# A change to a kernel

A Trainium2 kernel in raw Bass. Each change is traced through the code before it is run; then its result is given, and at the end why.

## The inputs

From the reference program:

~~~python
kernel_name = 'mk_hybrid_d1_jaxref_r8_a42d21'
~~~

The reference program's inputs, by name, type and shape:

~~~text
L0_attn_a_u: float32 [16, 256, 128]
L0_attn_a_W_in: float32 [548, 128]
L0_attn_a_conv_w: float32 [288, 1, 4]
L0_attn_a_conv_b: float32 [288]
L0_attn_a_dt_bias: float32 [4]
L0_attn_a_A_log: float32 [4]
L0_attn_a_D: float32 [4]
L0_attn_a_norm_w: float32 [256]
L0_attn_a_W_out: float32 [128, 256]
L0_attn_b_Win: float32 [512, 128]
L0_attn_b_A_log: float32 [256, 16]
L0_attn_b_WB: float32 [16, 128]
L0_attn_b_WC: float32 [16, 128]
L0_attn_b_Wdt: float32 [256, 128]
L0_attn_b_bdt: float32 [256]
L0_attn_b_dt_bias: float32 [256]
L0_attn_b_gamma: float32 [256]
L0_attn_b_beta: float32 [256]
L0_attn_b_Wout: float32 [128, 256]
L0_ffn_wqkv: float32 [2, 128, 1536]
L0_ffn_q_scale: float32 [2, 64]
L0_ffn_k_scale: float32 [2, 64]
L0_ffn_wo: float32 [2, 512, 128]
L0_ffn_ln_g: float32 [2, 128]
L0_ffn_ln_b: float32 [2, 128]
L0_ffn_w1: float32 [2, 128, 682]
L0_ffn_b1: float32 [2, 682]
L0_ffn_w2: float32 [2, 341, 128]
L0_ffn_b2: float32 [2, 128]
~~~

## The kernel

This version passes the check below. Parts that the changes do not touch are left out, as marked.

~~~python
import numpy as np
import concourse.bass as bass
from concourse import mybir
from contextlib import ExitStack
D, SEQ, BATCH = 128, 256, 16
NT = 2 * SEQ
PAIRS = BATCH // 2
NTOK = BATCH * SEQ
HEADS, DH, WINDOW, DEPTH = 8, 64, 64, 2
INNER = HEADS * DH
HID = 341
HID_TILES = [(0, 128), (128, 128), (256, HID - 256)]
DI = 256
NS = 16
SSD_HEADS = 4
CONV = 4
MASKED = -1e30
# ... lines 18 to 20 left out
LN_UNSCALE = 16 * float(np.log(2.0))
NORM_CLIP = 1e12
EPS = 1e-5
def layout(sizes):
    at, out = 0, {}
    for name, n in sizes:
        out[name] = (at, n)
# ... lines 28 to 35 stand in the diff
REST, N_REST = layout(
    [("rotary", 2 * 4 * DH)]
# ... lines 38 to 44 stand in the diff
    ctx = ExitStack()
    with ctx:
        def sb(name, shape, dt=f32):
            return ctx.enter_context(nc.sbuf_tensor(name, shape, dt))
        def sem(name):
            return ctx.enter_context(nc.semaphore(name))
        X = sb("X", [128, NTOK])
        first = sb("first", [128, N_FIRST])
        rest = sb("rest", [128, N_REST])
        tabs16 = sb("tabs16", [128, N_BF], bf16)
        def F(name, a=0, b=None, p=128):
            at, n = FIRST[name]
            return first[0:p, at + a:at + (n if b is None else b)]
        def W(name, a=0, b=None, p0=0, p=128):
            at, n = REST[name]
            return rest[p0:p, at + a:at + (n if b is None else b)]
        def T16(name, a=0, b=None, p=128):
            at, n = BF[name]
            return tabs16[0:p, at + a:at + (n if b is None else b)]
# ... lines 64 to 66 left out
        def shared(phase, shape):
            at = used.get(phase, 0)
            n = int(np.prod(shape[1:]))
            used[phase] = at + n
            assert used[phase] <= ARENA
            a = arena[0:shape[0], at:at + n]
            if len(shape) == 3:
                a = a.rearrange("p (a b) -> p a b", a=shape[1])
            if len(shape) == 4:
                a = a.rearrange("p (a b c) -> p a b c", a=shape[1], b=shape[2])
            return a
        psum = ctx.enter_context(nc.psum_tensor("psum", [128, 8, 512], f32))
        bank = [psum[:, k, :] for k in range(8)]
        STAT = bank[7]
        XC = sb("XC", [128, NT])
        CEN = sb("CEN", [128, NT])
        LSQ = sb("LSQ", [128, NT])
        LLOG = LRS = LSQ
        LRS2 = sb("LRS2", [128, NT])
        CEN2 = sb("CEN2", [128, NT])
        LSQ2 = sb("LSQ2", [128, NT])
# ... lines 88 to 92 left out
        ln_log = sem("ln_log")
        ln_rs = sem("ln_rs")
        ln_out = sem("ln_out")
        def pair(t):
            return t[:, :].rearrange("p (b t) -> p b t", b=2)
# ... lines 98 to 104 stand in the diff
        dt_bias_b = sb("dt_bias_b", [128, 2])
        out_bias_b = sb("out_bias_b", [128, 1])
        tab = sb("tab", [128, DEPTH, 2, 4, DH])
        b1f = sb("b1f", [128, DEPTH, 6])
        in_first = sem("in_first")
        in_x = sem("in_x")
        in_rest = sem("in_rest")
        pre_a = sem("pre_a")
# ... lines 113 to 119 stand in the diff
        used["mamba"] = used["ssd"]
        ZA = [ZS, shared("ssd", [128, 2, NT])]
        XA = [shared("ssd", [128, 2, NT]) for _ in range(2)]
        BA = [shared("ssd", [NS, NT]) for _ in range(2)]
        CA = [shared("ssd", [NS, NT]) for _ in range(2)]
# ... lines 125 to 132 stand in the diff
        a_dt = sem("a_dt")
        a_act = sem("a_act")
        a_sp = sem("a_sp")
        a_spd = sem("a_spd")
        a_adt1 = sem("a_adt1")
        a_adt = sem("a_adt")
# ... lines 139 to 144 stand in the diff
        a_mm = sem("a_mm")
        a_y = sem("a_y")
        a_yd = sem("a_yd")
        a_yg = sem("a_yg")
        a_ysq = sem("a_ysq")
# ... lines 150 to 156 left out
        R = shared("layers", [128, NTOK])
        QKT = [shared("layers", [128, 8, NT]) for _ in range(2)]
        VT = [shared("layers", [128, 4, INNER]) for _ in range(2)]
        OT = shared("layers", [128, 4, NT])
        HA = sb("HA", [128, NT])
# ... lines 162 to 174 left out
        GE = shared("layers", [128, 3, NT])
        S_BANK, P_BANK, O_BANK = (0, 1), 2, 4
        QK_BANK = (5, 6)
# ... lines 178 to 280 left out
        class Slot:
            def __init__(self, eng, ph, i, j, last=None):
                self.eng, self.ph, self.i, self.j = eng, ph, i, j
                last = j if last is None else last
# ... lines 285 to 291 left out
            def side(self, m=0):
# ... lines 293 to 296 left out
            def tokens(self, m):
                at = (self.j + m) % PAIRS * NT
                return bass.ds(self.i * (2 * NT) + at, NT) if self.looped else slice(at, at + NT)
            def wait_ge(self, semaphore, per, n, slot=0):
                self.count(semaphore, 2 * per, per * (SLOTS * self.ph + self.j + slot) + n)
# ... lines 302 to 326 left out
        class Turn:
# ... lines 328 to 333 left out
            def wait_ge(self, semaphore, per, n, pair=0):
                const = per * (self.j + pair) + n
                if self.looped:
                    assert const > 0
                    self.eng.wait_ge(semaphore, self.i * (2 * per) + const)
                elif const > 0:
                    self.eng.wait_ge(semaphore, const)
            def tokens(self, m):
                at = (self.j + m) * NT
# ... lines 343 to 368 left out
        def _(pool):
            pool.wait_ge(in_first, 32)
            def pool_heads(t):
                if not t.states:
                    return
                t.wait_ge(a_adt, 1, 1)
                for q in range(8):
# ... lines 376 to 385 stand in the diff
                    return
                for n in range(8):
                    part = n % 2
                    k.wait_ge(f_prod, 8, n + 1, slot=1)
                    nc.gpsimd.tensor_tensor(CQ[:, part, :], CQ[:, part, :], SQN[:, part, :], ALU.add).then_inc(f_rope, 1)
                    k.wait_ge(f_rope, 8, n + 1, slot=1)
                    k.wait_ge(f_sc, 8, n + 1, slot=1)
                    heads = CQ[:, part, :].rearrange("p (h d) -> p h d", d=DH)
                    nc.gpsimd.tensor_tensor(heads, heads, SC[:, part, :].unsqueeze(2).to_broadcast([128, HEADS, DH]),
                                            ALU.mult).then_inc(f_qk, 1)
# ... lines 396 to 399 left out
            def pool_turn(t):
                for k in range(STEPS):
                    if t.states:
# ... lines 403 to 406 left out
                        nc.gpsimd.tensor_tensor(WU[:, k % DEEP, :], RG[:, k % DEEP, :], U[t.j % 2][:, k % 2, :],
                                                ALU.mult).then_inc(m_wu, 1)
# ... lines 409 to 414 left out
                    if k == 22:
                        t.wait_ge(m_l1p, 1, 1, pair=1)
                        t.wait_ge(m_max, 2, 2, pair=1)
                        nc.gpsimd.tensor_tensor(LV[:, :, :], LV[:, :, :], PV[:, :, :], ALU.add).then_inc(m_dt, 1)
                    if k == 26:
# ... lines 420 to 422 left out
                        nc.gpsimd.tensor_tensor(U[(t.j + 1) % 2][:, :, :], LV[:, :, :], XI[:, :, :], ALU.mult).then_inc(m_u, 1)
# ... lines 424 to 427 left out
        def _(pe):
            mm = nc.tensor.matmul
            pe.wait_ge(in_first, 32)
            pe.wait_ge(pre_a, 1)
# ... lines 432 to 449 stand in the diff
                t.wait_ge(a_mm, 8, q + 1)
                if q == 0:
                    t.wait_ge(a_xt, 4, 4)
# ... lines 453 to 466 stand in the diff
                    t.wait_ge(a_xt, 4, 4)
                    mm(X_BANK[1], F("mean128"), XC[:, :], start=True, stop=True).then_inc(ln_mean, 1)
                elif h == 3:
                    t.wait_ge(ln_sq, 1, 1, pair=1)
                    mm(X_BANK[1], F("mean128"), LSQ[:, :], start=True, stop=True).then_inc(ln_var, 1)
                elif h == 6:
# ... lines 473 to 499 stand in the diff
                    for tt in (2 * part, 2 * part + 1):
                        for k in range(2):
                            at = 256 * (tt % 2) + 128 * k
                            last = nc.tensor.transpose(X_BANK[part][:, at:at + 128],
                                                       XA[(t.j + 1) % 2][:, k, 128 * tt:128 * tt + 128], F("ident"))
                    last.then_inc(a_xtp, 1)
            def a_pe_ending(t, h):
                if h in (3, 4):
                    half = h - 3
# ... lines 509 to 514 stand in the diff
                elif h in (8, 9):
                    half = h - 8
                    t.wait_ge(a_yn, 2, half + 1, pair=-1)
                    t.wait_ge(a_log, 1, 1, pair=-1)
                    last = mm(STAT, F("a_wout", 128 * half, 128 * half + 128), Y[:, half, :], start=half == 0, stop=half == 1)
                    if half:
                        last.then_inc(a_out, 1)
            def a_pe_turn(t):
                for h in range(16):
                    if t.states and h % 2 == 0:
# ... lines 525 to 531 stand in the diff
                    if t.before:
                        a_pe_ending(t, h)
                    if t.after:
                        a_pe_beginning(t, h)
                    if t.states and h % 2 and h >= 3:
# ... lines 537 to 542 left out
            for l in range(DEPTH):
                for g in range(2):
                    for m, (at, size) in enumerate(HID_TILES):
                        mm(bank[0][0:size, 8 * l + 3 * g + m:8 * l + 3 * g + m + 1],
                           W(f"w1{l}", HID * g + at, HID * g + at + size), W(f"lb{l}"), start=True, stop=True)
            for k in range(2):
                last = mm(bank[0][:, 16:17], W("b_wout", 128 * k, 128 * k + 128), W("b_beta", k, k + 1),
                          start=k == 0, stop=k == 1)
            last.then_inc(pre_ps, 1)
            pe.wait_ge(pre_b, 1)
            def scores(k, m, u):
# ... lines 554 to 556 left out
                s, rows = bank[S_BANK[u % 2]], slice(64 * (h % 2), 64 * (h % 2) + 64)
# ... lines 558 to 563 left out
            def flip(k, m, u):
                k.wait_ge(f_p, 16, u + 1, slot=m)
                k.wait_ge(f_pta if u % 2 else f_ptd, 8, (u + 1) // 2, slot=m)
                for c in range(3):
                    last = nc.tensor.transpose(bank[P_BANK][:, 128 * c:128 * c + 128],
                                               P[:, u % 2, 128 * c:128 * c + 128], F("ident"))
                last.then_inc(f_ptp, 1)
# ... lines 571 to 582 left out
            def out_projection(k, half):
# ... lines 584 to 588 left out
                for j in (2 * half, 2 * half + 1):
                    last = mm(STAT, W(f"wo{l}", 128 * j, 128 * j + 128), OT[:, j, :], start=j == 0, stop=j == 3)
                if half:
                    last.then_inc(f_at, 1)
            def inner_mean(k):
                k.wait_ge(inner.ready, 1, 1, slot=-1)
                mm(STAT, F("mean128"), HF[:, :], start=True, stop=True).then_inc(inner.mean, 1)
            def inner_var(k):
                k.wait_ge(inner.sq, 1, 1, slot=-1)
                mm(STAT, F("mean128"), LSQ[:, :], start=True, stop=True).then_inc(inner.var, 1)
            def hidden(k, half, m, done):
                at, size = HID_TILES[m]
# ... lines 601 to 619 left out
            def down_projection(k, m):
                size = HID_TILES[m][1]
                k.wait_ge(f_ga, 3, max(m, 1) + 1, slot=-1)
                last = mm(STAT, W(f"w2{k.layer(-1)}", 128 * m, 128 * m + 128, p=size), GE[0:size, m, :],
                          start=m == 0, stop=m == 2)
                if m == 2:
                    last.then_inc(f_ff, 1)
            def outer_mean(k):
# ... lines 628 to 631 left out
                mm(STAT, F("mean128"), XC[:, :], start=True, stop=True).then_inc(outer.mean, 1)
            def outer_var(k):
                k.wait_pair(outer.sq, 2)
                mm(STAT, F("mean128"), LSQ2[:, :], start=True, stop=True).then_inc(outer.var, 1)
            def project(k, m, n):
                tt, part = divmod(n, 2)
# ... lines 638 to 649 left out
            def to_features(k, m, n):
                part = n % 2
                k.wait_ge(f_qk, 8, n + 1, slot=m)
                for c in range(4):
                    last = nc.tensor.transpose(bank[QK_BANK[part]][:, 128 * c:128 * c + 128],
# ... lines 655 to 707 left out
            def half_sum(k, weight, source, done):
                last = mm(STAT, weight(k), source[:, k, :], start=k == 0, stop=k == 1)
                if k:
                    last.then_inc(done, 1)
# ... lines 712 to 725 left out
            def pe_beginning(t, k):
                if k == 1:
                    t.wait_ge(m_in, 1, 1, pair=1)
                    t.wait_ge(m_zs, 2, 2)
                    mm(SIDE, F("mean128"), XC[:, :], start=True, stop=True).then_inc(ln_mean, 1)
                elif k == 6:
                    pe_wait_ln(t, ln_sq)
                    mm(SIDE, F("mean128"), LSQ[:, :], start=True, stop=True).then_inc(ln_var, 1)
                elif k in (13, 14):
                    half = k - 13
                    if half == 0:
                        pe_wait_ln(t, ln_out)
# ... lines 738 to 758 left out
            def pe_turn(t):
# ... lines 760 to 764 left out
                for k in range(STEPS):
# ... lines 766 to 774 left out
                    if t.states:
# ... lines 776 to 778 left out
                        mm(ACC_BANK[k % 2], F("ident"), PC[:, k % DEEP, :], start=k < 2, stop=k >= STEPS - 2).then_inc(m_acc, 1)
# ... lines 780 to 782 left out
        def _(act):
# ... lines 784 to 787 left out
            A(a_exp[:, :], F("a_alog"), ACT.Exp).then_inc(pre_aexp, 1)
            act.wait_ge(pre_a, 1)
            def a_act_ending(t, h):
# ... lines 791 to 794 left out
                elif h == 6:
                    t.wait_ge(a_ms, 1, 1, pair=-1)
                    A(LRS2[:, :], STAT, ACT.Ln, bias=eps_col[:, :]).then_inc(a_log, 1)
                    t.wait_ge(a_log, 1, 1, pair=-1)
                    A(LRS2[:, :], LRS2[:, :], ACT.Exp, scale=-0.5).then_inc(a_rs, 1)
            def a_act_beginning(t, h):
                side = (t.j + 1) % 2
                if h == 2:
                    t.wait_ge(ln_cen, 1, 1, pair=1)
                    A(LSQ[:, :], CEN[:, :], ACT.Square).then_inc(ln_sq, 1)
                elif h == 4:
                    t.wait_ge(ln_var, 1, 1, pair=1)
                    A(LLOG[:, :], X_BANK[1], ACT.Ln, bias=eps_col[:, :]).then_inc(ln_log, 1)
                    t.wait_ge(ln_log, 1, 1, pair=1)
                    A(LRS[:, :], LLOG[:, :], ACT.Exp, scale=-0.5).then_inc(ln_rs, 1)
                elif h == 8:
                    t.wait_ge(a_spd, 2, 1, pair=1)
                    A(sp[:, 1, :], sp[:, 0, :], ACT.Abs).then_inc(a_sp, 1)
                    t.wait_ge(a_sp, 3, 1, pair=1)
                    A(sp[:, 2, :], sp[:, 1, :], ACT.Exp, scale=-1.0).then_inc(a_sp, 1)
                elif h == 10:
# ... lines 816 to 829 stand in the diff
                    nc.scalar.preload_act_table_set(EXP_LN)
            def a_act_turn(t):
# ... lines 832 to 840 stand in the diff
                        a_act_beginning(t, h)
            nc.scalar.preload_act_table_set(EXP_LN)
            pairs(act, a_act_turn)
            act.wait_ge(pre_b, 1)
            def exponentials(k, m, u):
# ... lines 846 to 848 left out
                A(P[:, u % 2, 64:256], s[:, 0:192], ACT.Exp, bias=NB[:, u % 2, 0:1], accum_out=LS[:, u % 2, 0:1])
                A(P[:, u % 2, 256:384], s[:, 256:384], ACT.Exp, bias=NB[:, u % 2, 1:2],
                  accum_out=LS[:, u % 2, 1:2]).then_inc(f_exp, 1)
            def flipped_act(k, m, u):
                k.wait_ge(f_ptp, 16, u + 1, slot=m)
                k.wait_ge(f_pv, 16, u - 1, slot=m)
                A(PT[:, 0, :], bank[P_BANK][:, 0:384], ACT.Copy).then_inc(f_pta, 1)
            def output(k, m, u):
# ... lines 857 to 860 left out
                A(OT[:, j, SEQ * b:SEQ * b + SEQ], bank[O_BANK][:, 0:256], ACT.Copy).then_inc(f_oe, 1)
# ... lines 862 to 864 left out
            def inverse_root(norm, wait, variance, root):
                wait(norm.var)
                A(root, variance, ACT.Ln, bias=eps_col[:, :]).then_inc(norm.log, 1)
                wait(norm.log)
                A(root, root, ACT.Exp, scale=-0.5).then_inc(norm.rs, 1)
            def gelus(k):
                for m, (at, size) in enumerate(HID_TILES):
                    k.wait_ge(f_g, 3, m + 1, slot=-1)
                    A(GE[0:size, m, :], HID_BANK[1][m][0:size, :], ACT.Gelu,
                      bias=b1f[0:size, k.layer(-1), 3 + m:4 + m]).then_inc(f_ge, 1)
# ... lines 875 to 879 left out
            def values(k, tt):
                k.wait_ge(f_vp, 4, tt + 1, slot=1)
                A(VT[k.side(1)][:, tt, :], V_BANK, ACT.Copy).then_inc(f_v, 1)
            def norms(k, m, n):
                k.wait_ge(f_ss, 8, n + 1, slot=m)
                A(SL[:, n % 2, :], SS[:, n % 2, :], ACT.Ln, bias=floor_col[:, :], scale=SS_SCALE).then_inc(f_sl, 1)
                k.wait_ge(f_sl, 8, n + 1, slot=m)
                A(SR[:, n % 2, :], SL[:, n % 2, :], ACT.Exp, bias=unscale_col[:, :], scale=-0.5).then_inc(f_sr, 1)
            def features(k, m, n):
                tt, part = divmod(n, 2)
                k.wait_ge(f_xp, 8, n + 1, slot=m)
                A(QKT[k.side(m)][:, 4 * part:4 * part + 4, 128 * tt:128 * tt + 128],
                  bank[QK_BANK[part]].rearrange("p (c t) -> p c t", t=128), ACT.Copy).then_inc(f_qkt, 1)
# ... lines 893 to 930 left out
            def act_ending(t, k):
# ... lines 932 to 935 left out
                elif k == 14:
                    t.wait_ge(m_var, 1, 1, pair=-1)
                    A(LRS2[:, :], STAT, ACT.Ln, bias=eps_col[:, :]).then_inc(m_log, 1)
                    t.wait_ge(m_log, 1, 1, pair=-1)
                    A(LRS2[:, :], LRS2[:, :], ACT.Exp, scale=-0.5).then_inc(m_rs, 1)
            def act_beginning(t, k):
                if k == 7:
                    t.wait_ge(ln_cen, 1, LN_M + 1, pair=1)
                    A(LSQ[:, :], CEN[:, :], ACT.Square).then_inc(ln_sq, 1)
                elif k == 14:
                    t.wait_ge(ln_var, 1, LN_M + 1, pair=1)
                    A(LLOG[:, :], SIDE, ACT.Ln, bias=eps_col[:, :]).then_inc(ln_log, 1)
                    t.wait_ge(ln_log, 1, LN_M + 1, pair=1)
                    A(LRS[:, :], LLOG[:, :], ACT.Exp, scale=-0.5).then_inc(ln_rs, 1)
                elif k == 18:
# ... lines 951 to 953 left out
                    for half in range(2):
                        t.wait_ge(m_vp, 2, half + 1, pair=1)
                        A(AV[:, half, :], (SIDE, STAT)[half], ACT.Abs, bias=dt_bias_b[:, half:half + 1]).then_inc(m_abs, 1)
                    t.wait_ge(m_abs, 2, 2, pair=1)
                    A(AV[:, :, :], AV[:, :, :], ACT.Exp, scale=-1.0).then_inc(m_exp, 1)
# ... lines 959 to 961 left out
                elif k in (22, 24):
                    half = (k - 22) // 2
                    t.wait_ge(m_xp, 2, half + 1, pair=1)
                    A(XI[:, half, :], SIDE, ACT.Copy).then_inc(m_xi, 1)
                elif k == 26:
                    t.wait_ge(m_bp, 1, 1, pair=1)
                    t.wait_ge(m_bc, NS, NS, pair=-1)
                    A(BS[(t.j + 1) % 2][0:32, :], SIDE[0:32, :], ACT.Copy).then_inc(m_bs, 1)
                elif k in (28, 30):
                    part = (k - 26) // 2
                    t.wait_ge(m_bd, 2, part, pair=1)
                    A(BS[(t.j + 1) % 2][32 * part:32 * part + 32, :], BR[32 * part:32 * part + 32, :],
                      ACT.Copy).then_inc(m_bs, 1)
# ... lines 975 to 983 left out
            def act_turn(t):
                for k in range(STEPS):
                    if t.states:
# ... lines 987 to 991 left out
                        A(RG[:, k % DEEP, :], d, ACT.Sigmoid, bias=sg_bias[:, c:c + 1], scale=-1.0).then_inc(m_rg, 1)
                        t.wait_ge(m_hs, 2 * STEPS, 2 * (k + 1 - DEEP))
                        A(AB[:, k % DEEP, :], d, ACT.Tanh, bias=th_bias[:, c:c + 1], scale=-0.5).then_inc(m_ab, 1)
# ... lines 995 to 1005 left out
        @block.vector
        def _(dve):
            v = nc.vector
            TT, TS, STT = v.tensor_tensor, v.tensor_scalar, v.scalar_tensor_tensor
# ... lines 1010 to 1025 stand in the diff
            last.then_inc(pre_a, 1)
            dve.wait_ge(in_x, 16)
            dve.wait_ge(pre_a, 1)
            def a_dve_ending(t, h):
                if h == 0:
                    t.wait_ge(a_y, 8, 8, pair=-1)
                    for k in range(2):
                        STT(Y[:, k, :], XA[(t.j - 1) % 2][:, k, :], F("a_d", k, k + 1), Y_BANK[k], ALU.mult, ALU.add).then_inc(a_yd, 1)
                elif h == 1:
                    for k in range(2):
                        t.wait_ge(a_yd, 2, k + 1, pair=-1)
                        TT(Y[:, k, :], Y[:, k, :], ZA[(t.j - 1) % 2][:, k, :], ALU.mult).then_inc(a_yg, 1)
                elif h == 7:
                    t.wait_ge(a_rs, 1, 1, pair=-1)
                    for k in range(2):
                        t.wait_ge(a_yg, 2, k + 1, pair=-1)
                        TT(Y[:, k, :], Y[:, k, :], LRS2[:, :], ALU.mult).then_inc(a_yn, 1)
                elif h == 10:
# ... lines 1044 to 1049 stand in the diff
                    t.wait_ge(ln_cen, 1, 1)
                    TS(XC[:, :], X[:, t.tokens(1)], 1.0, None, ALU.mult).then_inc(ln_in, 1)
                elif h == 1:
                    t.wait_ge(ln_mean, 1, 1, pair=1)
                    t.wait_ge(ln_in, 1, 1, pair=1)
                    TT(CEN[:, :], XC[:, :], X_BANK[1], ALU.subtract).then_inc(ln_cen, 1)
                elif h == 5:
# ... lines 1057 to 1066 stand in the diff
                elif h == 11:
                    t.wait_ge(a_spd, 2, 2, pair=1)
                    STT(sp[:, 5, :], sp[:, 3, :], -1.0, sp[:, 2, :], ALU.add, ALU.subtract).then_inc(a_adt1, 1)
                    t.wait_ge(a_adt1, 3, 1, pair=1)
                    t.wait_ge(a_sp, 3, 3, pair=1)
                    TT(sp[:, 6, :], sp[:, 4, :], sp[:, 5, :], ALU.subtract).then_inc(a_adt1, 1)
                    t.wait_ge(a_adt1, 3, 2, pair=1)
                    STT(sp[:, 7, :], sp[:, 0, :], 0.0, sp[:, 6, :], ALU.max, ALU.add).then_inc(a_adt1, 1)
                    t.wait_ge(a_adt1, 3, 3, pair=1)
                    STT(adt[:, side, :], sp[:, 7, :], -1.0, a_exp[:, :], ALU.mult, ALU.mult).then_inc(a_adt, 1)
                elif h == 15:
                    for tt in range(4):
                        t.wait_ge(a_xtp, 2, tt // 2 + 1, pair=1)
# ... lines 1080 to 1094 stand in the diff
                        a_dve_beginning(t, h)
            pairs(dve, a_dve_turn)
            dve.wait_ge(a_x, PAIRS)
            dve.wait_ge(in_rest, 16)
            dve.wait_ge(pre_ps, 1)
            for l in range(DEPTH):
                for g in range(2):
                    for m, (at, size) in enumerate(HID_TILES):
                        c = 3 * g + m
                        TT(b1f[0:size, l, c:c + 1], bank[0][0:size, 8 * l + c:8 * l + c + 1],
                           W(f"b1{l}", c, c + 1, p=size), ALU.add)
                TS(W(f"w1{l}"), W(f"w1{l}"), W(f"lg{l}"), None, ALU.mult)
                for t in range(2):
                    TT(tab[:, l, t, :, :].rearrange("p a d -> p (a d)"), W("rotary", 4 * DH * t, 4 * DH * t + 4 * DH),
                       W(f"qks{l}"), ALU.mult)
# ... lines 1110 to 1115 left out
            TS(th_bias[:, :], W("b_alog"), -0.5, float(0.5 * np.log(2.0)), ALU.mult, ALU.add).then_inc(pre_b, 1)
            dve.wait_ge(pre_b, 1)
            dve.wait_ge(a_x, PAIRS)
            def shifted(src, dst, done):
                TS(dst[0:64, :], src[0:64, :], 1.0, None, ALU.mult)
                TS(dst[64:128, :].rearrange("p (b t) -> p b t", b=2)[:, :, 1:],
                   src[64:128, :].rearrange("p (b t) -> p b t", b=2)[:, :, 0:SEQ - 1], 1.0, None, ALU.mult).then_inc(done, 1)
# ... lines 1123 to 1127 left out
            def probabilities(k, m, u):
# ... lines 1129 to 1132 left out
                TS(P[:, u % 2, 256:384], P[:, u % 2, 256:384], RC[:, u % 2, 1:2], None, ALU.mult).then_inc(f_p, 1)
# ... lines 1134 to 1137 left out
            def after_attention(k):
                r = R[:, k.tokens(-1)]
                k.wait_ge(f_at, 1, 1, slot=-1)
                TT(r, r, STAT, ALU.add).then_inc(f_r1, 1)
                k.wait_ge(f_r1, 1, 1, slot=-1)
                shifted(r, HF, inner.ready)
            def centre(norm, wait, src, mean, dst):
                wait(norm.mean)
                TT(dst, src, mean, ALU.subtract).then_inc(norm.cen, 1)
            def normalise(norm, wait, centred, root, dst):
                wait(norm.rs)
                wait(norm.cen)
                TT(dst, centred, root, ALU.mult).then_inc(norm.out, 1)
            def gated(k, m):
                size = HID_TILES[m][1]
                k.wait_ge(f_a, 3, m + 1, slot=-1)
                STT(GE[0:size, m, :], HID_BANK[0][m][0:size, :], b1f[0:size, k.layer(-1), m:m + 1],
                    GE[0:size, m, :], ALU.add, ALU.mult).then_inc(f_ga, 1)
            def after_feed_forward(k):
                r = R[:, k.tokens(-1)]
                k.wait_ge(f_ff, 1, 1, slot=-1)
                STT(r, STAT, W(f"b2{k.layer(-1)}"), r, ALU.add, ALU.add).then_inc(f_r2, 1)
                if k.layer(-1) == DEPTH - 1:
                    k.wait_ge(f_r2, 1, 1, slot=-1)
                    xs = X[:, k.tokens(-1)]
                    TT(xs, xs, r, ALU.add).then_inc(f_x, 1)
# ... lines 1164 to 1171 left out
            def products(k, m, n):
                tt, part = divmod(n, 2)
# ... lines 1174 to 1181 left out
                for r in range(2):
                    sin = t[:, 2 + part, 32 * r:32 * r + 32].unsqueeze(1).to_broadcast([128, HEADS, 32])
                    last = TT(y[:, :, r, :], x[:, :, 1 - r, :], sin, ALU.mult)
                last.then_inc(f_prod, 1)
            def sums(k, m, n):
                k.wait_ge(f_sq, 8, n + 1, slot=m)
                k.wait_ge(f_sl, 8, n - 1, slot=m)
                v.reduce_sum(SS[:, n % 2, :], SQN[:, n % 2, :].rearrange("p (h d) -> p h d", d=DH), AX.X).then_inc(f_ss, 1)
            def clipped(k, m, n):
                k.wait_ge(f_sr, 8, n + 1, slot=m)
                k.wait_ge(f_qk, 8, n - 1, slot=m)
                TS(SC[:, n % 2, :], SR[:, n % 2, :], NORM_CLIP, None, ALU.min).then_inc(f_sc, 1)
            def dve_dense(k, h):
# ... lines 1195 to 1200 left out
                if k.outer and h == 0:
                    if k.j > -2:
                        k.wait_pair(outer.cen, 1)
                    TS(XC[:, :], X[:, k.tokens(2)], 1.0, None, ALU.mult).then_inc(outer.ready, 1)
# ... lines 1205 to 1245 left out
            def states(t, k):
# ... lines 1247 to 1249 left out
                for b in range(2):
                    cols = slice(SEQ * b, SEQ * b + SEQ)
                    v.tensor_tensor_scan(HS[:, k % 2, cols], AB[:, k % DEEP, cols], VB[:, k % 2, cols], 0.0,
                                         ALU.mult, ALU.add).then_inc(m_hs, 1)
            def times_c(t, k):
                if k % 2 == 0:
                    t.wait_ge(m_bc, NS, k // 2 + 1)
                t.wait_ge(m_hs, 2 * STEPS, 2 * k + 2)
                t.wait_ge(m_acc, STEPS, k + 1 - DEEP)
                TT(PC[:, k % DEEP, :], HS[:, k % 2, :], C_BANK[k // 2 % 2], ALU.mult).then_inc(m_pc, 1)
            def dve_ending(t, k):
                if k in (0, 1):
                    t.wait_ge(m_acc, STEPS, STEPS - 1 + k, pair=-1)
                    t.wait_ge(m_zs, 2, k + 1, pair=-1)
                    TT(Y[:, k, :], ZM[(t.j - 1) % 2][:, k, :], ACC_BANK[k], ALU.mult).then_inc(m_g, 1)
                elif k in (5, 6):
# ... lines 1266 to 1268 left out
                    TT(Y[:, half, :], Y[:, half, :], STAT, ALU.subtract).then_inc(m_cen, 1)
                elif k in (14, 15):
# ... lines 1271 to 1273 left out
                    TT(Y[:, half, :], Y[:, half, :], LRS2[:, :], ALU.mult).then_inc(m_n, 1)
                elif k == 22:
                    xs = X[:, t.tokens(-1)]
                    t.wait_ge(m_out, 1, 1, pair=-1)
                    STT(xs, STAT, out_bias_b[:, :], xs, ALU.add, ALU.add).then_inc(m_x, 1)
            def dve_beginning(t, k):
                if k == 0:
                    t.wait_ge(ln_cen, 1, LN_M + 1)
                    TS(XC[:, :], X[:, t.tokens(1)], 1.0, None, ALU.mult).then_inc(m_in, 1)
                elif k == 3:
                    t.wait_ge(ln_mean, 1, LN_M + 1, pair=1)
                    t.wait_ge(m_in, 1, 1, pair=1)
                    TT(CEN[:, :], XC[:, :], SIDE, ALU.subtract).then_inc(ln_cen, 1)
                elif k == 12:
# ... lines 1288 to 1291 left out
                    TT(HN[:, :], CEN[:, :], LRS[:, :], ALU.mult).then_inc(ln_out, 1)
                elif k == 15:
                    t.wait_ge(m_exp, 1, 1, pair=1)
                    t.wait_ge(m_ld, 1, 1)
                    TS(WV[:, :, :], AV[:, :, :], 1.0, None, ALU.add).then_inc(m_w, 1)
                    for half in range(2):
                        TS(PV[:, half, :], (SIDE, STAT)[half], dt_bias_b[:, half:half + 1], 0.0,
                           ALU.add, ALU.max).then_inc(m_max, 1)
                elif k == 16:
                    t.wait_ge(m_w, 1, 1, pair=1)
                    STT(AV[:, :, :], WV[:, :, :], -1.0, AV[:, :, :], ALU.add, ALU.subtract).then_inc(m_lost, 1)
# ... lines 1303 to 1310 left out
                elif k == 25:
                    t.wait_ge(m_dt, 1, 1, pair=1)
                    t.wait_ge(m_ln, 1, 1, pair=1)
                    TS(WV[:, :, :], LV[:, :, :], 1e-19, None, ALU.max).then_inc(m_dc, 1)
                elif k in (28, 31):
# ... lines 1316 to 1318 left out
                    TT(z, z, SIDE, ALU.mult).then_inc(m_zs, 1)
# ... lines 1320 to 1339 left out
def shape_tables():
    p = np.arange(128)
    one = np.ones((128, 128), np.float32)
    le = (p[:, None] <= p[None, :]).astype(np.float32)
    strict = (p[:, None] > p[None, :]).astype(np.float32)
    half = np.arange(0, DH, 2, dtype=np.float32)
    inv_freq = (1.0 / 10000.0 ** (half / DH)).astype(np.float32)
    t = np.arange(SEQ, dtype=np.float32)
    freqs = (t[:, None] * inv_freq[None, :]).astype(np.float32).astype(np.float64)
    base = (half.astype(np.float64) + 0.4 * DH) / (1.4 * DH)
    scale = base[None, :] ** ((t.astype(np.float64) - SEQ // 2) / (WINDOW // 2))[:, None]
    cos, sin = np.cos(freqs), np.sin(freqs)
    def halves(a, sign):
        return np.concatenate([sign * a, a], 1)
    kinds = [halves(QK_SCALE * cos * scale, 1), halves(cos / scale, 1), halves(QK_SCALE * sin * scale, -1),
# ... lines 1355 to 1373 stand in the diff
    out = np.zeros((128, total), dtype)
    for name, (at, n) in sizes.items():
        a = parts[name]
        out[:a.shape[0], at:at + n] = a
    return out
def kernel(**inputs):
# ... lines 1380 to 1382 left out
    g = {k: np.asarray(a) for k, a in inputs.items()}
    x = np.ascontiguousarray(g["L0_attn_a_u"].transpose(2, 0, 1).reshape(D, NTOK))
    f, r, b = shape_tables()
    A = {k[10:]: a for k, a in g.items() if k.startswith("L0_attn_a_")}
    B = {k[10:]: a for k, a in g.items() if k.startswith("L0_attn_b_")}
    L = {k[7:]: a for k, a in g.items() if k.startswith("L0_ffn_")}
# ... lines 1389 to 1395 stand in the diff
        "a_wout": cols(A["W_out"].T, 2)})
    for l in range(DEPTH):
        b1 = np.zeros((2, 3 * 128), np.float32)
        b1[:, :HID] = L["b1"][l].reshape(2, HID)
        w2 = np.zeros((3 * 128, D), np.float32)
        w2[:HID] = L["w2"][l]
        qs, ks = L["q_scale"][l], L["k_scale"][l]
        r.update({
            f"wqkv{l}": L["wqkv"][l], f"wo{l}": cols(L["wo"][l], 4),
            f"w1{l}": L["w1"][l], f"w2{l}": cols(w2, 3), f"b1{l}": b1.reshape(6, 128).T, f"b2{l}": L["b2"][l][:, None],
            f"lg{l}": L["ln_g"][l][:, None], f"lb{l}": L["ln_b"][l][:, None],
            f"qks{l}": np.tile(np.concatenate([qs, ks, np.roll(qs, DH // 2), np.roll(ks, DH // 2)])[None, :], (128, 1))})
    r.update({
        "b_win": B["Win"].T, "b_wbc": np.concatenate([B["WB"], B["WC"]]).T, "b_wdt": B["Wdt"].T,
        "b_alog": cols(B["A_log"], 2), "b_bdt": cols(B["bdt"][:, None], 2), "b_dtb": cols(B["dt_bias"][:, None], 2),
        "b_gamma": cols(B["gamma"][:, None], 2), "b_beta": cols(B["beta"][:, None], 2), "b_wout": cols(B["Wout"].T, 2)})
    arrays = {"x": x, "first": pack(FIRST, N_FIRST, f, np.float32), "rest": pack(REST, N_REST, r, np.float32),
# ... lines 1413 to 1420 left out
~~~

## The check

Each version is built for the chip and then run in the instruction-level simulator with its race detector on. The run must end, and the outputs must be finite and agree with the reference within bounds. A version can fail by a data race, a semaphore race, a deadlock, NaN or inf, wrong values, a read of memory that it has not written, or a refusal by the build. The simulator fills memory that was never written with NaN and refuses most reads of bytes that still belong to an earlier tile.

## Change 1, to the kernel above

~~~diff
--- before.py
+++ after.py
@@ -28,8 +28,8 @@
         at += n
     return out, at
 FIRST, N_FIRST = layout([
-    ("ident", 128), ("mean128", 128), ("mean256", 128), ("ones", 128), ("le", 128), ("strict", 256),
-    ("a_win", 548), ("a_convw", CONV * 288), ("a_convb", 2), ("a_convb_bc", 1), ("a_dtb", 16),
+    ("ident", 128), ("mean128", 128), ("mean256", 128), ("ones", 128), ("mask3", 384), ("strict", 128),
+    ("a_win", 548), ("a_convc", 3 * CONV), ("a_convb", 2), ("a_convb_bc", 1), ("a_dtb", 16),
     ("a_alog", 16), ("a_d", 2), ("a_normw", 2), ("a_wout", 2 * 128)])
 LAYER = [("wqkv", 3 * INNER), ("wo", 4 * 128), ("w1", 2 * HID), ("w2", 3 * 128),
          ("b1", 6), ("b2", 1), ("lg", 1), ("lb", 1), ("qks", 4 * DH)]
@@ -38,7 +38,7 @@
     + [(f"{name}{l}", n) for l in range(DEPTH) for name, n in LAYER]
     + [("b_win", 4 * 128), ("b_wbc", 32), ("b_wdt", 2 * 128), ("b_alog", 2 * NS), ("b_bdt", 2), ("b_dtb", 2),
        ("b_gamma", 2), ("b_beta", 2), ("b_wout", 2 * 128)])
-BF, N_BF = layout([("ident16", 128), ("band", 384), ("causal", 384), ("sel", 32 * 128)])
+BF, N_BF = layout([("ident16", 128), ("band", 384), ("sel", 32 * 128)])
 def program(nc, x_in, first_in, rest_in, bf_in, out):
     f32, bf16 = mybir.dt.float32, mybir.dt.bfloat16
     ACT, ALU, AX = mybir.ActivationFunctionType, mybir.AluOpType, mybir.AxisListType
@@ -98,7 +98,7 @@
         eps_col = sb("eps_col", [128, 1])
         floor_col = sb("floor_col", [128, 1])
         unscale_col = sb("unscale_col", [128, 1])
-        convW = sb("convW", [128, CONV, 304])
+        win_bc = sb("win_bc", [128, 48])
         a_exp = sb("a_exp", [128, 16])
         sg_bias = sb("sg_bias", [128, 2 * NS])
         th_bias = sb("th_bias", [128, 2 * NS])
@@ -113,7 +113,7 @@
         pre_aexp = sem("pre_aexp")
         pre_ps = sem("pre_ps")
         pre_b = sem("pre_b")
-        XN = sb("XN", [128, 2, SEQ + CONV - 1])
+        XN = sb("XN", [128, 2, SEQ])
         ZS = shared("ssd", [128, 2, NT])
         Y = shared("ssd", [128, 2, NT])
         YS = shared("ssd", [128, 2, NT])
@@ -125,8 +125,10 @@
         sp = sb("sp", [128, 8, 16])
         adt = sb("adt", [128, 2, 16])
         SEG_BANK, Y_BANK, CB_BANK, X_BANK = (bank[0], bank[1]), (bank[2], bank[3]), bank[4], (bank[6], bank[5])
-        AM = sb("AM", [128, 2, 3, 128])
-        LM = shared("ssd", [128, 2, 384])
+        AM = sb("AM", [128, 2, 2, 128])
+        CBM = shared("ssd", [128, 2, 384])
+        BCT = shared("ssd", [48, 2, SEQ])
+        offb = sb("offb", [128, 2, 8])
         MM = shared("ssd", [128, 2, 384])
         XT = [shared("ssd", [128, 4, DI]) for _ in range(2)]
         a_z = sem("a_z")
@@ -139,6 +141,10 @@
         a_xtp = sem("a_xtp")
         a_xt = sem("a_xt")
         a_cb = sem("a_cb")
+        a_cbm = sem("a_cbm")
+        a_cv = sem("a_cv")
+        a_ob = sem("a_ob")
+        a_offb = sem("a_offb")
         a_am = sem("a_am")
         a_seg = sem("a_seg")
         a_lm = sem("a_lm")
@@ -376,10 +382,8 @@
                     b, h = divmod(q, SSD_HEADS)
                     t.wait_ge(a_seg, 8, q - 1)
                     a = adt[:, t.j % 2, :].rearrange("p (b t h) -> p b t h", b=2, t=2)[:, b, :, h:h + 1]
-                    nc.gpsimd.tensor_tensor(AM[:, q % 2, 0:2, :], F("strict").rearrange("p (t s) -> p t s", t=2),
-                                            a.to_broadcast([128, 2, 128]), ALU.mult)
-                    nc.gpsimd.tensor_tensor(AM[:, q % 2, 2, :], F("ones"), a[:, 1, :].to_broadcast([128, 128]),
-                                            ALU.mult).then_inc(a_am, 1)
+                    nc.gpsimd.tensor_tensor(AM[:, q % 2, :, :], F("mask3", 0, 256).rearrange("p (t s) -> p t s", t=2),
+                                            a.to_broadcast([128, 2, 128]), ALU.mult).then_inc(a_am, 1)
             pairs(pool, pool_heads)
             def pool_slot(k):
                 if not k.pre:
@@ -432,18 +436,21 @@
             def segsum(t, q):
                 seg = SEG_BANK[q % 2]
                 t.wait_ge(a_am, 8, q + 1)
-                t.wait_ge(a_lm, 8, q - 1)
-                mm(seg[:, 0:384], T16("ident16"), T16("causal"), start=True, stop=False)
-                mm(seg[:, 0:128], AM[:, q % 2, 0, :], F("le"), start=False, stop=False)
-                mm(seg[:, 128:256], AM[:, q % 2, 0, :], F("ones"), start=False, stop=False)
-                mm(seg[:, 128:256], AM[:, q % 2, 2, :], F("le"), start=False, stop=False)
-                mm(seg[:, 256:384], AM[:, q % 2, 1, :], F("le"), start=False, stop=True).then_inc(a_seg, 1)
+                t.wait_ge(a_mm, 8, q - 1)
+                mm(seg[:, 0:256], F("strict"), AM[:, q % 2, :, :].rearrange("p t s -> p (t s)"), start=True, stop=True)
+                mm(seg[:, 256:384], F("ones"), AM[:, q % 2, 0, :], start=True, stop=True).then_inc(a_seg, 1)
+            def off_diagonal(t):
+                t.wait_ge(a_adt, 1, 1)
+                t.wait_ge(a_act, 6, 6)
+                tile0 = adt[:, t.j % 2, :].rearrange("p (b t h) -> p b t h", b=2, t=2)[:, :, 1, :]
+                mm(STAT[:, 0:8], F("strict"), tile0, start=True, stop=True).then_inc(a_ob, 1)
             def c_times_b(t, b):
                 ba, ca = BA[t.j % 2], CA[t.j % 2]
                 t.wait_ge(a_act, 6, 4)
-                t.wait_ge(a_mm, 8, 4 * b)
-                mm(CB_BANK[:, 0:256], ba[:, SEQ * b:SEQ * b + 128], ca[:, SEQ * b:SEQ * b + SEQ], start=True, stop=True)
-                mm(CB_BANK[:, 256:384], ba[:, SEQ * b + 128:SEQ * b + SEQ], ca[:, SEQ * b + 128:SEQ * b + SEQ],
+                t.wait_ge(a_cbm, 2, b)
+                mm(CB_BANK[:, 0:128], ba[:, SEQ * b + 128:SEQ * b + SEQ], ca[:, SEQ * b + 128:SEQ * b + SEQ],
+                   start=True, stop=True)
+                mm(CB_BANK[:, 128:384], ba[:, SEQ * b:SEQ * b + 128], ca[:, SEQ * b:SEQ * b + SEQ],
                    start=True, stop=True).then_inc(a_cb, 1)
             def head_out(t, q):
                 b, h = divmod(q, SSD_HEADS)
@@ -453,14 +460,11 @@
                     t.wait_ge(a_yd, 2, 2, pair=-1)
                 y = Y_BANK[h // 2][64 * (h % 2):64 * (h % 2) + 64, :]
                 xh = XT[t.j % 2][:, :, DH * h:DH * h + DH]
-                mm(y[:, SEQ * b:SEQ * b + SEQ], xh[:, 2 * b, :], MM[:, q % 2, 0:256], start=True, stop=False)
-                mm(y[:, SEQ * b + 128:SEQ * b + SEQ], xh[:, 2 * b + 1, :], MM[:, q % 2, 256:384],
+                mm(y[:, SEQ * b:SEQ * b + SEQ], xh[:, 2 * b, :], MM[:, q % 2, 128:384], start=True, stop=False)
+                mm(y[:, SEQ * b + 128:SEQ * b + SEQ], xh[:, 2 * b + 1, :], MM[:, q % 2, 0:128],
                    start=False, stop=True).then_inc(a_y, 1)
-            def conv(t, columns, dst, first_tap):
-                for c in (first_tap, first_tap + 1):
-                    last = mm(dst, convW[:, c, columns], XN[:, :, c:c + SEQ], start=c == 0, stop=c == CONV - 1)
-                if first_tap:
-                    last.then_inc(a_z, 1)
+            def raw(t, weight, dst):
+                mm(dst, weight, XN[:, :, :], start=True, stop=True).then_inc(a_z, 1)
             def a_pe_beginning(t, h):
                 if h == 1:
                     t.wait_ge(ln_in, 1, 1, pair=1)
@@ -473,27 +477,22 @@
                     t.wait_ge(ln_out, 1, 1, pair=1)
                     for tt in range(4):
                         b, tile = divmod(tt, 2)
-                        last = mm(X_BANK[1][:, 4 * tt:4 * tt + 4], XN[:, b, 3 + 128 * tile:131 + 128 * tile],
+                        at = 4 * (2 * b + 1 - tile)
+                        last = mm(X_BANK[1][:, at:at + 4], XN[:, b, 128 * tile:128 + 128 * tile],
                                   F("a_win", 544, 548), start=True, stop=True)
                     last.then_inc(a_dt, 1)
-                    conv(t, slice(0, 128), X_BANK[0], 0)
-                elif h == 7:
-                    conv(t, slice(0, 128), X_BANK[0], 2)
+                    raw(t, F("a_win", 256, 384), X_BANK[0])
                 elif h == 8:
                     t.wait_ge(a_spd, 2, 1, pair=1)
-                    conv(t, slice(128, 256), X_BANK[1], 0)
+                    raw(t, F("a_win", 384, 512), X_BANK[1])
                 elif h == 9:
-                    conv(t, slice(128, 256), X_BANK[1], 2)
-                elif h == 11:
-                    t.wait_ge(a_act, 6, 1, pair=1)
-                    conv(t, slice(256, 304), X_BANK[0][0:48, :], 0)
-                    conv(t, slice(256, 304), X_BANK[0][0:48, :], 2)
+                    t.wait_ge(a_cv, 12, 4, pair=1)
+                    raw(t, win_bc[:, :], X_BANK[0][0:48, :])
                 elif h == 12:
-                    t.wait_ge(a_act, 6, 2, pair=1)
+                    t.wait_ge(a_cv, 12, 8, pair=1)
                     t.wait_ge(a_x, 1, 1, pair=-1)
                     for half, dst in enumerate((X_BANK[1], STAT)):
-                        mm(dst, F("a_win", 128 * half, 128 * half + 128), XN[:, :, 3:3 + SEQ],
-                           start=True, stop=True).then_inc(a_z, 1)
+                        raw(t, F("a_win", 128 * half, 128 * half + 128), dst)
                 elif h in (14, 15):
                     part = h - 14
                     t.wait_ge(a_act, 6, (4, 5)[part], pair=1)
@@ -509,6 +508,7 @@
                     t.wait_ge(a_ysq, 2, half + 1, pair=-1)
                     if half == 0 and t.states:
                         t.wait_ge(a_act, 6, 6)
+                        t.wait_ge(a_offb, 1, 1)
                     last = mm(STAT, F("mean256"), YS[:, half, :], start=half == 0, stop=half == 1)
                     if half:
                         last.then_inc(a_ms, 1)
@@ -525,7 +525,8 @@
                         if h == 0:
                             c_times_b(t, 0)
                             segsum(t, 0)
-                        if h == 8:
+                            off_diagonal(t)
+                        if h == 6:
                             c_times_b(t, 1)
                         if h < 14:
                             segsum(t, h // 2 + 1)
@@ -816,14 +817,14 @@
                     t.wait_ge(a_spd, 2, 2, pair=1)
                     A(sp[:, 4, :], sp[:, 3, :], ACT.Ln).then_inc(a_sp, 1)
                     for k in range(2):
-                        t.wait_ge(a_z, 5, k + 1, pair=1)
-                        A(XA[side][:, k, :], X_BANK[k], ACT.Silu, bias=F("a_convb", k, k + 1)).then_inc(a_act, 1)
+                        t.wait_ge(a_cv, 12, 4 * k + 4, pair=1)
+                        A(XA[side][:, k, :], XA[side][:, k, :], ACT.Silu, bias=F("a_convb", k, k + 1)).then_inc(a_act, 1)
                     nc.scalar.preload_act_table_set(EXP_LN)
                 elif h == 13:
                     for k, dst in enumerate((BA, CA)):
-                        t.wait_ge(a_z, 5, 3, pair=1)
+                        t.wait_ge(a_cv, 12, 12, pair=1)
                         rows = slice(32 * k, 32 * k + NS)
-                        A(dst[side][:, :], X_BANK[0][rows, :], ACT.Silu, bias=F("a_convb_bc")[rows, :]).then_inc(a_act, 1)
+                        A(dst[side][:, :], BCT[rows, :, :].rearrange("p b t -> p (b t)"), ACT.Silu, bias=F("a_convb_bc")[rows, :]).then_inc(a_act, 1)
                     for k in range(2):
                         t.wait_ge(a_z, 5, k + 4, pair=1)
                         A(ZA[side][:, k, :], (X_BANK[1], STAT)[k], ACT.Silu).then_inc(a_act, 1)
@@ -832,9 +833,15 @@
                 for h in range(16):
                     if t.states and h % 2 == 0:
                         q = h // 2
+                        seg = SEG_BANK[q % 2]
+                        if q == 0:
+                            t.wait_ge(a_ob, 1, 1)
+                            A(offb[:, t.j % 2, :], STAT[:, 0:8], ACT.Copy).then_inc(a_offb, 1)
                         t.wait_ge(a_seg, 8, q + 1)
-                        t.wait_ge(a_mm, 8, q - 1)
-                        A(LM[:, q % 2, :], SEG_BANK[q % 2][:, 0:384], ACT.Exp).then_inc(a_lm, 1)
+                        A(seg[:, 0:256], seg[:, 0:256], ACT.Exp)
+                        if q == 0:
+                            t.wait_ge(a_offb, 1, 1)
+                        A(seg[:, 256:384], seg[:, 256:384], ACT.Exp, bias=offb[:, t.j % 2, q:q + 1]).then_inc(a_lm, 1)
                     if t.before:
                         a_act_ending(t, h)
                     if t.after:
@@ -1010,16 +1017,14 @@
             v.memset(eps_col[:, :], EPS)
             v.memset(floor_col[:, :], SS_FLOOR)
             v.memset(unscale_col[:, :], LN_UNSCALE)
-            v.memset(XN[:, :, 0:CONV - 1], 0.0)
+            v.memset(win_bc[:, :], 0.0)
             v.memset(HA[:, :], 0.0)
             v.memset(HF[:, :], 0.0)
             v.memset(P[:, :, :], 0.0)
             dve.wait_ge(in_first, 32)
             dve.wait_ge(pre_aexp, 1)
-            for c in range(CONV):
-                TT(convW[:, c, 0:272], F("a_win", 256, 528), F("a_convw", 288 * c, 288 * c + 272), ALU.mult)
-                TT(convW[:, c, 288:304], F("a_win", 528, 544), F("a_convw", 288 * c + 272, 288 * c + 288), ALU.mult)
-                v.memset(convW[:, c, 272:288], 0.0)
+            v.tensor_copy(win_bc[:, 0:16], F("a_win", 512, 528))
+            v.tensor_copy(win_bc[:, 32:48], F("a_win", 528, 544))
             for k in range(2):
                 last = TS(F("a_wout", 128 * k, 128 * k + 128), F("a_wout", 128 * k, 128 * k + 128),
                           F("a_normw", k, k + 1), None, ALU.mult)
@@ -1044,6 +1049,16 @@
                     xs = X[:, t.tokens(-1)]
                     t.wait_ge(a_out, 1, 1, pair=-1)
                     TT(xs, xs, STAT, ALU.add).then_inc(a_x, 1)
+            def conv(t, g, src, dst, rows=128):
+                t.wait_ge(a_z, 5, g + 1, pair=1)
+                TS(dst, src, F("a_convc", 4 * g + 3, 4 * g + 4, p=rows), None, ALU.mult).then_inc(a_cv, 1)
+                for i in (1, 2, 3):
+                    t.wait_ge(a_cv, 12, 4 * g + i, pair=1)
+                    STT(dst[:, :, i:], src[:, :, 0:SEQ - i], F("a_convc", 4 * g + 3 - i, 4 * g + 4 - i, p=rows),
+                        dst[:, :, i:], ALU.mult, ALU.add).then_inc(a_cv, 1)
+            def masked_cb(t, b):
+                t.wait_ge(a_cb, 2, b + 1)
+                TT(CBM[:, b, :], CB_BANK[:, 0:384], F("mask3"), ALU.mult).then_inc(a_cbm, 1)
             def a_dve_beginning(t, h):
                 side = (t.j + 1) % 2
                 if h == 0:
@@ -1057,10 +1072,16 @@
                     t.wait_ge(ln_rs, 1, 1, pair=1)
                     t.wait_ge(ln_cen, 1, 1, pair=1)
                     t.wait_ge(a_z, 5, 5)
-                    TT(XN[:, :, CONV - 1:], pair(CEN), pair(LRS), ALU.mult).then_inc(ln_out, 1)
+                    TT(XN[:, :, :], pair(CEN), pair(LRS), ALU.mult).then_inc(ln_out, 1)
                 elif h == 7:
                     t.wait_ge(a_dt, 1, 1, pair=1)
                     TT(sp[:, 0, :], X_BANK[1][:, 0:16], F("a_dtb"), ALU.add).then_inc(a_spd, 1)
+                    conv(t, 0, pair(X_BANK[0]), pair(XA[side][:, 0, :]))
+                elif h == 8:
+                    conv(t, 1, pair(X_BANK[1]), pair(XA[side][:, 1, :]))
+                elif h == 10:
+                    t.wait_ge(a_act, 6, 4)
+                    conv(t, 2, pair(X_BANK[0][0:48, :]), BCT[:, :, :], rows=48)
                 elif h == 9:
                     t.wait_ge(a_sp, 3, 2, pair=1)
                     TS(sp[:, 3, :], sp[:, 2, :], 1.0, None, ALU.add).then_inc(a_spd, 1)
@@ -1080,15 +1101,19 @@
                         at = 256 * (tt % 2)
                         TT(XT[side][:, tt, :].rearrange("p (h d) -> p h d", h=SSD_HEADS),
                            X_BANK[tt // 2][:, at:at + 256].rearrange("p (h d) -> p h d", h=SSD_HEADS),
-                           sp[:, 7, 4 * tt:4 * tt + 4].unsqueeze(2).to_broadcast([128, SSD_HEADS, DH]), ALU.mult).then_inc(a_xt, 1)
+                           sp[:, 7, 4 * (tt ^ 1):4 * (tt ^ 1) + 4].unsqueeze(2).to_broadcast([128, SSD_HEADS, DH]), ALU.mult).then_inc(a_xt, 1)
             def a_dve_turn(t):
                 for h in range(16):
                     if t.states and h % 2 == 0:
                         q = h // 2
-                        t.wait_ge(a_cb, 2, q // 4 + 1)
+                        if q == 0:
+                            masked_cb(t, 0)
+                        t.wait_ge(a_cbm, 2, q // 4 + 1)
                         t.wait_ge(a_lm, 8, q + 1)
                         t.wait_ge(a_y, 8, q - 1)
-                        TT(MM[:, q % 2, :], LM[:, q % 2, :], CB_BANK[:, 0:384], ALU.mult).then_inc(a_mm, 1)
+                        TT(MM[:, q % 2, :], SEG_BANK[q % 2][:, 0:384], CBM[:, q // 4, :], ALU.mult).then_inc(a_mm, 1)
+                        if q == 3:
+                            masked_cb(t, 1)
                     if t.before:
                         a_dve_ending(t, h)
                     if t.after:
@@ -1355,19 +1380,18 @@
              halves(sin / scale, -1)]
     rotary = np.stack(kinds, 1).reshape(2, 128, 4 * DH).transpose(1, 0, 2).reshape(128, 2 * 4 * DH)
     f = {"ident": np.eye(128, dtype=np.float32), "mean128": one / 128, "mean256": one / 256, "ones": one,
-         "le": le, "strict": np.concatenate([strict, strict], 1)}
+         "mask3": np.concatenate([le, le, one], 1), "strict": strict}
     r = {"rotary": rotary.astype(np.float32)}
     q, k = p[:, None], p[None, :]
     k1 = np.arange(192)[None, :] + 64
     ok1 = (k1 <= q + 128) & (k1 >= q + 128 - WINDOW)
     ok0 = (k <= q) & (k >= q - WINDOW)
     band = np.concatenate([ok1, np.zeros((128, 64), bool), ok0], 1)
-    causal = np.concatenate([le > 0, np.ones((128, 128), bool), le > 0], 1)
     sel = np.zeros((128, 32, 128), np.float32)
     for s in range(32):
         for part in range(3):
             sel[32 * part + s, s, :] = 1.0
-    b = {"ident16": np.eye(128), "band": np.where(band, 0.0, MASKED), "causal": np.where(causal, 0.0, MASKED),
+    b = {"ident16": np.eye(128), "band": np.where(band, 0.0, MASKED),
          "sel": sel.reshape(128, 32 * 128)}
     return f, r, b
 def pack(sizes, total, parts, dtype):
@@ -1389,7 +1413,9 @@
     def cols(a, n):
         return a.reshape(n, 128, -1).transpose(1, 0, 2).reshape(128, -1)
     f.update({
-        "a_win": A["W_in"].T, "a_convw": np.tile(A["conv_w"][:, 0, :].T.reshape(1, -1), (128, 1)),
+        "a_win": A["W_in"].T, "a_convc": np.concatenate([cols(A["conv_w"][:256, 0, :], 2), np.pad(
+            np.pad(A["conv_w"][256:, 0, :].reshape(2, NS, CONV), ((0, 0), (0, 32 - NS), (0, 0))).reshape(64, CONV),
+            ((0, 64), (0, 0)))], 1),
         "a_convb": cols(A["conv_b"][:256, None], 2), "a_convb_bc": np.pad(A["conv_b"][256:].reshape(2, NS), ((0, 0), (0, 32 - NS))).reshape(64, 1),
         "a_dtb": np.tile(A["dt_bias"][None, :], (128, 4)), "a_alog": np.tile(A["A_log"][None, :], (128, 4)),
         "a_d": cols(np.repeat(A["D"], DH)[:, None], 2), "a_normw": cols(A["norm_w"][:, None], 2),
~~~

### Trace

1. The hunks in order.
 - Tables: `le` goes, `strict` shrinks to 128, `mask3` (384) enters, `a_convw` becomes `a_convc` (12), `causal` goes.
 - Buffers: `convW` becomes `win_bc` [128,48]; `XN` loses its padding; `AM` shrinks; `LM` goes; `CBM`, `BCT`, `offb` enter.
 - Semaphores added: `a_cbm`, `a_cv`, `a_ob`, `a_offb`.
 - Pool: one product per head into `AM`.
 - PE: new `segsum`, `off_diagonal` into STAT, reordered `CB_BANK`, reordered `MM` use, `raw` in place of `conv`, permuted dt columns.
 - ACT: exp in place in the SEG banks, `offb` copy, Silu from `XA` and `BCT`.
 - DVE: `win_bc` setup, `conv` on 4 taps, `masked_cb`, `MM` from PSUM, `tt ^ 1`.
 - Host: packing of `mask3` and `a_convc`.

2. Does the space hold? The "ssd" phase in words is 3072 (ZS, Y, YS) + 1024 + 2048 (XA) + 1024 + 1024 + 768 (CBM) + 512 (BCT) + 768 + 2048 = 12288. "layers" takes at least R 4096 + QKT 8192 + VT 4096 + OT 2048 + GE 1536 = 19968 under the same assert, so ARENA is large enough. `used["mamba"] = used["ssd"]` is taken before the changed lines. The other buffers shrink on balance: `convW` alone was 1216 words.

3. Decay arithmetic. dt of tile lands at `4 * (2 * b + 1 - tile)`, so index t=0 of `adt` is tile 1 and t=1 is tile 0. `AM[:, ., 0]` = le·a(tile 1), `AM[:, ., 1]` = le·a(tile 0). `strict.T @ AM` at [m,n] sums a[p] over m<p<=n: the diagonal blocks, tile 1 in 0:128 and tile 0 in 128:256. `ones.T @ AM0` gives the prefix of tile 1 up to n. `off_diagonal` picks t=1, so it sums tile 0 over p>m, in column 4b+h = q, which is what `offb[:, t.j % 2, q:q + 1]` reads. The sum of both is the off-diagonal exponent. Where n<m the sum is 0, exp gives 1, and `mask3` = [le, le, one] zeroes the product.

4. Do the block orders agree? `CB_BANK` 0:128 is tile 1×tile 1, and 128:384 is tile 0 against both tiles. `head_out` uses `MM` 128:384 with `xh[:, 2 * b, :]` over all 256 outputs, then 0:128 with tile 1 over the second half. `4 * (tt ^ 1)` equals the dt position: tt=0 gives 4, tt=1 gives 0. `a_dtb` and `a_alog` repeat every four columns, so the permutation leaves them valid.

5. Convolution. `cols(conv_w[:256], 2)` is [128,8], the B/C part is [128,4], together 12. Channel rows 0:16 and 32:48 match `win_bc` columns. Tap 3-i multiplies x[t-i], written only to `dst[:, :, i:]` per batch, so the old zero padding is not needed. The first `TS` writes every element of dst, the zero rows 16:32 of `BCT` included.

6. Counts of `a_cv`: four per group, three groups, 12 per pair. Within g the waits are 4g+1..4g+3 before each dependent tap, so each same-engine read after write is guarded; the Trainium skill, on the vector engine, says its drain alone does not make that safe. `a_z`: 1 at h=6, 2 at h=8, 3 at h=9, 4 and 5 at h=12, matching `g + 1` and `k + 4`.

7. Banks 6 and 5. h=6 writes bank 6 after the h=1 wait `a_xt, 4, 4`. h=9 rewrites it after `a_cv` 4, when group 0 has been read. Bank 5 holds dt, read under `a_spd` 1 before h=8 writes it; h=12 overwrites it after `a_cv` 8. Transpose part 0 into bank 6 waits `a_act` 4, which needs `a_cv` 12, so group 2 has been read. Part 1 waits `a_act` 5, past the ZA read. No two engines meet there.

8. SEG banks. `segsum(q)` waits `a_mm` for q-1, meaning `MM` of q-2 has read the bank; that also covers ACT, since `MM` waited `a_lm`. The ACT increment sits on the second exp and its queue is FIFO. At q=0 of pair j the constant is 8j-1, the last use of bank 0 being q=6. ACT writes PSUM in fp32, which is legal; `MM` and `CBM` each take one PSUM input.

9. STAT: can `off_diagonal` overwrite live data? It waits `a_act` 6, the last z read. The ending's mean waits `a_offb` when `t.states`. In turn 0 there is no ending, and the h=12 wait on `a_x` has constant 0 and vanishes. Yet `segsum(2)` at h=2 waited `a_mm` 1, hence `a_lm` 1, after the `offb` copy. That closes it. `offb` itself is waited before its use as bias.

10. `CBM` and `CB_BANK`. `c_times_b(t, 0)` waits 2j of `a_cbm`, and b=1 at h=6 waits 2j+1. DVE `masked_cb(t, 1)` after q=3 waits `a_cb` 2, issued by PE at h=6 before `segsum(4)`. `segsum(4)` needs `a_mm` 3, already passed. q=4 waits `a_cbm` 2. No cycle.

11. Cycle through the new conv? DVE h=7 needs PE h=6; PE h=8 needs DVE h=7's `a_spd` and, for `segsum(5)`, `a_mm` 4 from DVE h=6. DVE h=8 needs ACT h=8's exp (PE h=6) and PE h=8. PE h=9 needs `a_cv` 4. DVE h=10 needs PE h=9; ACT h=10 needs DVE h=9; ACT h=13 needs DVE h=10 and PE h=12. Every edge points to an earlier or equal step, with no return. In the branch list, h=10 preceding h=9 is only text order.

12. Reuse of old data. `BCT` is rewritten after `a_act, 6, 4` of the current pair, past its two Silu reads. `XA` of the same parity was read by DVE at h=0 of this turn, before conv at h=7, with DVE's own `a_yd` waits at h=1 between; its transposes finished under `a_xtp`. `XN` is rewritten after `a_z` 5. `AM` is guarded by `a_seg`. `adt` read by PE is past by the chain `a_ob`, `a_lm`.

13. `win_bc`: `v.memset(win_bc[:, :], 0.0)` then two `tensor_copy` on the same engine with no semaphore between. These are write after write, with three large memsets in between; the skill states the vector queue is strict FIFO, and a held-back drain precedes the next op. Its warning concerns a read after write. Nothing reads `win_bc` before `pre_a`, incremented by a later DVE instruction. Whether the detector flags a same-queue overwrite is not stated, so a small doubt remains.

14. Operands: partition starts are 0 or 32, the rearranged 3-D moving operands have the count of their 2-D outputs, and the two-input vector operations start in one quadrant. Names `le` and `causal` have no printed reader left.

15. Weighing: no certain fault. The riskiest new access is STAT through `off_diagonal`, closed by `t.wait_ge(a_act, 6, 6)` and `t.wait_ge(a_offb, 1, 1)`. A race report on `win_bc` is only a possibility. The forecast is a pass.

Verdict before the run: it passes the check (chance of passing: 85 in 100).

### Result

The version failed with a data race.

~~~text
RaceCondition: Single-core race (core 0)
WRITE(win_bc) without proper synchronization with prior op WRITE(win_bc) which is DVE instruction #4, but this WRITE is only synchronized with DVE instructions through #0.
Prior Instruction I-16505 : DVE Memset out=[dt.float32@win_bc_set:[[48, 128], [1, 48]]] mode=Const constant=0 
Current Instruction I-16511 : DVE TensorCopy wait:S[pre_aexp]>=1 out=[dt.float32@win_bc_set:[[48, 128], [1, 16]]] in=[dt.float32@first_set+1536:[[1879, 128], [1, 16]]] 
~~~

## Trying a fix

The message names two VectorE writes of `win_bc`: instruction #4, `v.memset(win_bc[:, :], 0.0)`, over all 48 columns, and the first `tensor_copy`, over 16 columns. VectorE's program order does not count as synchronization: at the copy, VectorE is known finished only through #0, and the copy's wait on `pre_aexp` orders nothing after #4. Step 13 named this pair but wrongly let queue order excuse it. The new full-width memset set the race off; the second copy, columns 32:48, has the same overlap. The old code cleared only the gap 272:288 of each `convW` row. A repair needs either a wait or an explicit drain between the writes, or disjoint writes. Clearing only columns 16:32 cures both overlaps with no new count, and the three writes still cover 0:48.

~~~diff
--- before.py
+++ after.py
@@ -1018,5 +1018,5 @@
             v.memset(floor_col[:, :], SS_FLOOR)
             v.memset(unscale_col[:, :], LN_UNSCALE)
-            v.memset(win_bc[:, :], 0.0)
+            v.memset(win_bc[:, 16:32], 0.0)
             v.memset(HA[:, :], 0.0)
             v.memset(HF[:, :], 0.0)
~~~

The memset takes 16:32 and the copies 0:16 and 32:48, so no write overlaps another and every column is defined before `pre_a`. `BCT` rows 16:32 remain zero. No semaphore count or space changes. The run stopped during setup, so the new convolution, the in-place exponentials and the STAT reuse were not yet exercised; their printed waits appear sufficient, including each `a_cv` step. A hidden second fault is the main risk, and a pass is likely. Chance of passing: 84 in 100.

The patched version passed the check.

The pass confirms that the disjoint writes cure the fault: one line changes, with no added order and nothing of change 1 given up. It also bears out the waits that the first run stopped short of, among them those on `a_cv`, `a_offb` and `a_cbm`, as far as this run exercises them; the patched version was not run on a chip. The printed set-up shows no other overlap of this kind.

## Why change 1 failed

The deciding rule comes from the message: VectorE's queue order does not order two overlapping writes of one SBUF buffer; a wait or an explicit drain must. It is not a rule for every engine: the two matmuls of `head_out` write overlapping columns of `y` in PSUM with no semaphore between them, and the patched version passes.

A chip would likely be unharmed (not run): three memsets stand between, and the Trainium skill reports that one intervening DVE op removed a measured stale read, though that was a read after write, not a write after write.

The trace in hindsight. Step 13 went wrong. It quoted the right pair and then excused it with "the skill states the vector queue is strict FIFO, and a held-back drain precedes the next op", which takes issue order as completion order. "Nothing reads `win_bc` before `pre_a`" guards readers, not the second write.

The printed code showed the convention. The DVE program waits on its own semaphores between dependent steps, as in `t.wait_ge(a_yd, 2, k + 1, pair=-1)` before the next write of `Y`. The removed block wrote `convW[:, c, 0:272]`, `convW[:, c, 288:304]` and `convW[:, c, 272:288]`, which needed no order among themselves.

Step 15 then ranked the race report as only a possibility, though neither write waits for the other on any schedule. Step 14's "partition starts are 0 or 32" left out `y` in `head_out`, which starts at 64 for odd heads; that slice is unchanged and did no harm. Steps 6, 8 and 10, which carry the counts of `a_cv`, `a_mm` and `a_cbm`, hold on recounting.

To carry over. When a change fills a raw Bass buffer with a memset and then overwrites part of it on the same engine, check that the writes are disjoint, or that a wait or an explicit drain orders the second behind the first, as a wait on a semaphore raised by the first or by a later compute instruction of that engine does; queue order alone does not satisfy the race detector there.
